# A change to a kernel

A Trainium2 kernel in Tile for eight cores. Each change is traced through the code before it is run; then its result is given, and at the end why.

## The inputs

From the reference program:

~~~python
kernel_name = 'mk_adj_resnorm_d1_adj_r2_b3974e'
_drawn_inputs = setup_float32
def setup_float32(seed: int=0):
    np.random.seed(seed)
    _w = jnp.asarray
    def _rec_inputs():
        import jax
        import jax.numpy as jnp
        _gk = jax.random.key(0)
        x = -0.0002928 + 1 * jax.random.normal(jax.random.fold_in(_gk, 1), (2048, 512), jnp.float32)
        _w = (1.0 + jnp.arange(2048, dtype=jnp.float32)) ** (-0.5)
        _w = _w / _w.mean()
        _pij = jnp.clip(0.00195312 * _w[:, None] * _w[None, :], 0.0, 1.0)
        _a = jax.random.uniform(jax.random.fold_in(_gk, 2), (2048, 2048)) < _pij
        _af = _a.astype(jnp.float32)
        adj = _af
        return (x, adj)
    x, adj = _rec_inputs()
    def _L0_gnn_setup():
        import jax, jax.numpy as jnp
        import numpy as np
        N = 2048
        D_IN = 512
        H = 16
        DH = D_IN // H
        ALPHA = 0.2
        MASK_VAL = -65500.0
        key = jax.random.key(0)
        ks = jax.random.split(key, 7)
        x = jax.random.normal(ks[0], (N, D_IN), dtype=jnp.float32)
        adj = jax.random.randint(ks[1], (N, N), 0, 2).astype(jnp.float32)
        s = 1.0 / np.sqrt(D_IN)
        W_seq = jax.random.normal(ks[2], (D_IN, D_IN), dtype=jnp.float32) * s
        a1 = jax.random.normal(ks[3], (DH,), dtype=jnp.float32) / np.sqrt(DH)
        a2 = jax.random.normal(ks[4], (DH,), dtype=jnp.float32) / np.sqrt(DH)
        W_out = jax.random.normal(ks[5], (D_IN, D_IN), dtype=jnp.float32) * s
        b_out = jax.random.normal(ks[6], (D_IN,), dtype=jnp.float32) * 0.01
        return {'x': x, 'adj': adj, 'W_seq': W_seq, 'a1': a1, 'a2': a2, 'W_out': W_out, 'b_out': b_out}
    _L0_gnn_all = _L0_gnn_setup()
    _L0_gnn_in = {k: v for k, v in _L0_gnn_all.items() if k in ('W_seq', 'a1', 'a2', 'W_out', 'b_out')}
    del _L0_gnn_all
    return {'x': x, 'adj': adj, 'L0_gnn_W_seq': _L0_gnn_in['W_seq'], 'L0_gnn_a1': _L0_gnn_in['a1'], 'L0_gnn_a2': _L0_gnn_in['a2'], 'L0_gnn_W_out': _L0_gnn_in['W_out'], 'L0_gnn_b_out': _L0_gnn_in['b_out']}
def setup_float32(seed=0):
    import zlib
    import numpy as np
    out = dict(_drawn_inputs(seed))
    spreads = {}
    factors = {'L0_gnn_b_out': 7.183}
    for name, (base, spread) in spreads.items():
        noise = np.random.default_rng([zlib.crc32(name.encode()), seed]).standard_normal(out[name].shape)
        drawn = base * np.exp(spread * noise) if base else spread * noise
        out[name] = jnp.asarray(drawn.astype(out[name].dtype))
    for name, factor in factors.items():
        out[name] = (out[name] * factor).astype(out[name].dtype)
    return out
def setup_inputs():
    return {k: jnp.asarray(v).astype(jnp.bfloat16) for k, v in setup_float32(0).items()}
~~~

## The kernel

This version passes the check below.

~~~python
import concourse.bass as bass
import concourse.tile as tile
from concourse import mybir
from concourse.libnrt import PhysicalAddress, get_dma_mask_from_physical, logical_to_physical_core_id
from concourse.masks import make_identity
A = mybir.AluOpType
ACT = mybir.ActivationFunctionType
AX = mybir.AxisListType
ET = mybir.EngineType
BF = mybir.dt.bfloat16
F32 = mybir.dt.float32
G8 = [list(range(8))]
NJ = 16
NI = 16
W33 = 33
W67 = 67
BANKS = ((0, 6), (6, 11), (11, 16))
NACT = (0, 0, 1, 1, 1, 1, 1, 1, 1, 2, 1, 2, 1, 2, 2, 1)
HALF = 5
def bank(it):
    b = 0 if it < 6 else 1 if it < 11 else 2
    return b, it - BANKS[b][0]
def input_shard_spec():
    return {"L0_gnn_W_seq": (None, ("core_a", "core_b", "hbm"))}
def kernel(tc, ins, outs):
    nc = tc.nc
    x, adj = ins["x"], ins["adj"]
    out = outs[0]
    with (
        tc.sbuf_pool(name="const", bufs=1) as cp,
        tc.sbuf_pool(name="keep", bufs=1) as kp,
    ):
        w = cp.tile([128, 4, 64], BF, name="w")
        nc.scalar.dma_start(out=w[:], in_=ins["L0_gnn_W_seq"].rearrange("(k p) c -> p k c", p=128))
        a12 = cp.tile([128, 2, 32], BF, name="a12")
        nc.scalar.dma_start(out=a12[:, 0, :], in_=ins["L0_gnn_a1"][:].partition_broadcast(128))
        nc.scalar.dma_start(out=a12[:, 1, :], in_=ins["L0_gnn_a2"][:].partition_broadcast(128))
        nc.scalar.preload_act_table_set("natural_log_exp_and_others")
        wo = kp.tile([128, 4, 512], BF, name="wo")
        bo = cp.tile([1, 512], BF, name="bo")
        xn = kp.tile([128, 2, 512], BF, name="xn")
        hid = kp.tile([128, NI, 64], BF, name="hid")
        hall = kp.tile([128, 2, 8, 64], BF, name="hall")
        ones = cp.tile([128, 256], BF, name="ones")
        nc.vector.memset(ones[:], 1.0)
        ident = cp.tile([128, 128], BF, name="ident")
        make_identity(nc, ident[:])
        eps = cp.tile([128, 1], F32, name="eps")
        nc.gpsimd.memset(eps[:], 1e-5)
        with (
            tc.sbuf_pool(name="big", bufs=1) as bp,
            tc.sbuf_pool(name="mm", bufs=6) as mpool,
            tc.sbuf_pool(name="pm", bufs=3) as ppool,
            tc.psum_pool(name="work", bufs=2) as wk,
        ):
            xT = bp.tile([128, 4, 2048], BF, name="xT")
            aT = bp.tile([128, NJ, 2048], BF, name="aT")
            ih_ = [slice(0, 1024), slice(1024, 2048)]
            for k in range(0, 4, 2):
                nc.sync.dma_start_transpose(xT[:, k:k + 2, ih_[0]], x[ih_[0], k * 128:(k + 2) * 128])
            nc.sync.dma_start_transpose(aT[:, 0:2, ih_[0]], adj[ih_[0], 0:256])
            for k in range(0, 4, 2):
                nc.sync.dma_start_transpose(xT[:, k:k + 2, ih_[1]], x[ih_[1], k * 128:(k + 2) * 128])
            nc.sync.dma_start_transpose(aT[:, 0:2, ih_[1]], adj[ih_[1], 0:256])
            for c in range(2, NJ, 2):
                nc.sync.dma_start_transpose(aT[:, c:c + 2, :], adj[:, c * 128:(c + 2) * 128])
            nc.sync.dma_start(out=wo[:], in_=ins["L0_gnn_W_out"].rearrange("(k p) c -> p k c", p=128))
            nc.sync.dma_start(out=bo[:], in_=ins["L0_gnn_b_out"][None, :])
            pid = nc.sync.partition_id()
            nc.sync.dma_start(out=xn[:], in_=x[bass.ds(pid * 256, 256), :].rearrange("(g p) f -> p g f", p=128))
            wa = cp.tile([128, 4, 4], BF, name="wa")
            prod = cp.tile([128, 2, 8, 32], F32, name="prod")
            waf = cp.tile([128, 2, 8], F32, name="waf")
            wv = w[:].rearrange("p k (h d) -> p (k h) d", d=32)
            for s in range(2):
                eng = nc.vector if s == 0 else nc.gpsimd
                eng.tensor_tensor(
                    out=prod[:, s], in0=wv, in1=a12[:, s, None, :].to_broadcast([128, 8, 32]), op=A.mult)
            for s in range(2):
                nc.vector.tensor_reduce(out=waf[:, s], in_=prod[:, s], axis=AX.X, op=A.add)
                nc.vector.tensor_copy(
                    out=wa[:, :, s * 2:(s + 1) * 2], in_=waf[:, s].rearrange("p (k h) -> p k h", h=2))
            R = bp.tile([128, 2, 2, 1024], BF, name="R")
            G = [cp.tile([128, 8, 2], F32, name=f"G{i}") for i in range(2)]
            nG = [cp.tile([128, 8, 2], F32, name=f"nG{i}") for i in range(2)]
            Fx = [cp.tile([128, 8, 2], F32, name=f"F{i}") for i in range(2)]
            VF = [bp.tile([128, 4, 2, W33], BF, name=f"VF{i}") for i in range(4)]
            VE = [bp.tile([128, 4, W67], BF, name=f"VE{i}") for i in range(4)]
            for q in range(4):
                nc.gpsimd.memset(VE[q][:, :, 0], 1.0)
            smax = cp.tile([128, 2], F32, name="smax")
            cu = cp.tile([128, 2 * W33], BF, name="cu")
            em = cp.tile([128, NI], F32, name="em")
            Us = bp.tile([128, NI, 2 * W33], BF, name="Us")
            rec = cp.tile([128, NI, 2], F32, name="rec")
            Ms, Ps = {}, {}
            def keyside_mm(ps, i, ks):
                for k in ks:
                    for c in range(8):
                        nc.tensor.matmul(ps[:, c, :], xT[:, k, (i * 8 + c) * 128:(i * 8 + c + 1) * 128], wa[:, k, :],
                                         start=(k == 0 and c == 0), stop=(k == 3), skip_group_check=True)
            def keyside_act(ps, i):
                nc.scalar.activation(out=G[i][:], in_=ps[:, :, 2:4], func=ACT.Exp, scale=0.8)
                nc.scalar.activation(out=Fx[i][:], in_=ps[:, :, 2:4], func=ACT.Exp, scale=0.2)
                nc.gpsimd.tensor_scalar(out=nG[i][:], in0=G[i][:], scalar1=-1.0, scalar2=None, op0=A.mult)
            def keyside_max(ps, i):
                nc.vector.tensor_reduce(out=smax[:, i:i + 1], in_=ps[:], axis=AX.XY, op=A.max,
                                        apply_absolute_value=True)
            def values_mm(pv, q):
                for c in range(4):
                    for k in range(4):
                        nc.tensor.matmul(pv[:, c].rearrange("p h d -> p (h d)"),
                                         xT[:, k, (q * 4 + c) * 128:(q * 4 + c + 1) * 128], w[:, k, :],
                                         start=(k == 0), stop=(k == 3))
            def values_dve(pv, q):
                fs = Fx[q // 2][:, (q % 2) * 4:(q % 2) * 4 + 4, :]
                nc.vector.tensor_tensor(out=VF[q][:, :, :, 0:32], in0=pv[:],
                                        in1=fs[:, :, :, None].to_broadcast([128, 4, 2, 32]), op=A.mult)
            def values_pool(q):
                sl = slice((q % 2) * 4, (q % 2) * 4 + 4)
                nc.gpsimd.tensor_copy(out=VF[q][:, :, :, 32], in_=Fx[q // 2][:, sl, :])
                nc.gpsimd.tensor_tensor(out=VE[q][:, :, 1:].rearrange("p c (h w) -> p c h w", w=W33), in0=VF[q][:],
                                        in1=G[q // 2][:, sl, :, None].to_broadcast([128, 4, 2, W33]), op=A.mult)
            def new_m(c):
                if c not in Ms:
                    Ms[c] = mpool.tile([128, 2, 2, 1024], BF, name="M")
                return Ms[c]
            def new_p(c):
                if c not in Ps:
                    Ps[c] = ppool.tile([128, 2, 2, 1024], BF, name="P")
                return Ps[c]
            def max_op(c, h, halves):
                M = new_m(c)
                o = M[:, :, h, :] if len(halves) == 2 else M[:, halves[0], h, :]
                r = R[:, :, h, :] if len(halves) == 2 else R[:, halves[0], h, :]
                if h < NACT[c]:
                    nc.scalar.activation(out=o, in_=r, func=ACT.Relu, bias=nG[c // 8][:, c % 8, h:h + 1], scale=1.0)
                else:
                    nc.vector.tensor_scalar(out=o, in0=r, scalar1=G[c // 8][:, c % 8, h:h + 1], scalar2=None, op0=A.max)
            def max_act(c, halves=(0, 1)):
                for h in range(NACT[c]):
                    max_op(c, h, halves)
            def max_dve(c, halves=(0, 1)):
                for h in (1, 0):
                    if h >= NACT[c]:
                        max_op(c, h, halves)
            def mask(eng, c, ih, hs):
                a, b = hs[0], hs[-1] + 1
                if b - a == 1:
                    eng.tensor_tensor(out=new_p(c)[:, ih, a, :], in0=Ms[c][:, ih, a, :], in1=aT[:, c, ih_[ih]], op=A.mult)
                else:
                    eng.tensor_tensor(out=new_p(c)[:, ih, a:b], in0=Ms[c][:, ih, a:b],
                                      in1=aT[:, c, None, ih_[ih]].to_broadcast([128, 2, 1024]), op=A.mult)
            RQ = [(1, 0), (1, 1), (0, 0), (0, 1)]
            def r_mm(rps, ih, n, ks):
                h, f = RQ[n]
                o = ih * 1024 + f * 512
                for k in ks:
                    nc.tensor.matmul(rps[n][:], wa[:, k, h:h + 1].to_broadcast([128, 128]), xT[:, k, o:o + 512],
                                     start=(k == 0), stop=(k == 3))
            def r_exp(rps, ih, n):
                h, f = RQ[n]
                nc.scalar.activation(out=R[:, ih, h, f * 512:(f + 1) * 512], in_=rps[n][:], func=ACT.Exp, scale=-0.8)
            with tc.manual_schedule(engines={ET.PE, ET.DVE, ET.Activation, ET.Pool}):
                with tc.psum_pool(name="pro", bufs=6) as pro:
                    dm = pro.tile([128, 512], F32, name="pp")
                    for _ in range(18):
                        nc.tensor.matmul(dm[:, 0:256], ones[:, 0:128], ones[:], start=True, stop=True)
                    rps = [pro.tile([128, 512], F32, name="pp") for _ in range(4)]
                    kps = wk.tile([128, 8, 4], F32, name="wkps")
                    for ks in ((0, 1), (2, 3)):
                        r_mm(rps, 0, 0, ks)
                        r_mm(rps, 0, 1, ks)
                        keyside_mm(kps, 0, ks)
                    for n in (2, 3):
                        r_mm(rps, 0, n, range(4))
                    r_exp(rps, 0, 0)
                    r_exp(rps, 0, 1)
                    keyside_act(kps, 0)
                    r_exp(rps, 0, 2)
                    r_exp(rps, 0, 3)
                    pv = wk.tile([128, 4, 2, 32], F32, name="wkps")
                    values_mm(pv, 0)
                    max_op(0, 1, (0,))
                    mask(nc.gpsimd, 0, 0, (1,))
                    keyside_max(kps, 0)
                    for c in range(1, HALF):
                        max_op(c, 1, (0,))
                    mask(nc.gpsimd, 1, 0, (1,))
                    max_op(0, 0, (0,))
                    max_op(1, 0, (0,))
                    mask(nc.vector, 0, 0, (0,))
                    values_dve(pv, 0)
                    values_pool(0)
                    mask(nc.vector, 1, 0, (0,))
                    for c in range(2, HALF):
                        max_act(c, (0,))
                    rps = [pro.tile([128, 512], F32, name="pp") for _ in range(4)]
                    kps1 = wk.tile([128, 8, 4], F32, name="wkps")
                    for n in range(4):
                        r_mm(rps, 1, n, (0, 1))
                    keyside_mm(kps1, 1, (0, 1))
                    for n in range(4):
                        r_mm(rps, 1, n, (2, 3))
                    keyside_mm(kps1, 1, (2, 3))
                    for n in range(4):
                        r_exp(rps, 1, n)
                    keyside_act(kps1, 1)
                with tc.psum_pool(name="acc", bufs=1, reuse_waits="tile") as accp:
                    Uacc = [accp.tile([128, n - m, 2, W33], F32, name=f"U{i}") for i, (m, n) in enumerate(BANKS)]
                    Aacc = [accp.tile([128, n - m, W67], F32, name=f"A{i}") for i, (m, n) in enumerate(BANKS)]
                    Ah = [a[:, :, 1:].rearrange("p i (h w) -> p i h w", w=W33) for a in Aacc]
                    def adj_ve(c):
                        n = 1 + NACT[c] * W33
                        rhs = VE[c // 4][:, c % 4, 0:n] if n > 1 else ones[:, 0:1]
                        for it in range(NI):
                            b, o = bank(it)
                            nc.tensor.matmul(Aacc[b][:, o, 0:n], aT[:, c, it * 128:(it + 1) * 128],
                                             rhs, start=(c == 0 and o == 0), stop=False, skip_group_check=True)
                    def acc_mm(acc, src, c, its, first):
                        for it in its:
                            b, o = bank(it)
                            for h in range(2):
                                nc.tensor.matmul(acc[b][:, o, h, :],
                                                 src[c][:, it // 8, h, (it % 8) * 128:(it % 8 + 1) * 128],
                                                 VF[c // 4][:, c % 4, h, :], start=(first and o == 0 and h == 0),
                                                 stop=False, skip_group_check=True)
                    def u_mm(c):
                        acc_mm(Uacc, Ms, c, range(NI), c == 0)
                    def a_mm(c):
                        acc_mm(Ah, Ps, c, range(NI), False)
                    for c in range(NJ):
                        last = c == NJ - 1
                        if c < 10:
                            adj_ve(c)
                        elif c < 13:
                            adj_ve(2 * c - 10)
                            adj_ve(2 * c - 9)
                        if c == 0:
                            for e in range(HALF):
                                max_op(e, 1, (1,))
                            for e in range(2):
                                max_op(e, 0, (1,))
                            for e in range(2, HALF):
                                max_act(e, (1,))
                            keyside_max(kps1, 1)
                        for e in (c + 1,) if c < 11 else (12, 13) if c == 11 else (14, 15) if c == 12 else ():
                            if e >= HALF:
                                max_act(e)
                                max_dve(e)
                        if c < NJ - 1:
                            mask(nc.gpsimd, c, 1, (1,))
                        if c >= 2:
                            mask(nc.vector, c, 0, (0, 1))
                        if c == 12:
                            for b, (m, n) in enumerate(BANKS):
                                nc.vector.tensor_scalar(out=em[:, m:n], in0=Aacc[b][:, :, 0], scalar1=0.0,
                                                        scalar2=None, op0=A.is_equal)
                        mask(nc.vector, c, 1, (0,) if c < NJ - 1 else (0, 1))
                        if c in (1, 4, 6):
                            q = (1, 4, 6).index(c) + 1
                            pv = wk.tile([128, 4, 2, 32], F32, name="wkps")
                            values_mm(pv, q)
                            values_dve(pv, q)
                            values_pool(q)
                        if c < 13:
                            u_mm(c)
                        elif c == 13:
                            u_mm(13)
                            u_mm(14)
                        if c >= 1:
                            a_mm(c - 1)
                        if c == 13:
                            u_mm(15)
                        if c == 9:
                            cps = wk.tile([128, 2 * W33], F32, name="wkps")
                            order = [j for j in sorted(range(NJ), key=lambda j: -NACT[j]) if NACT[j]]
                            for j in order:
                                n = NACT[j] * W33
                                nc.tensor.matmul(cps[:, 0:n], ones[:, 0:128], VE[j // 4][:, j % 4, 1:1 + n],
                                                 start=(j == order[0]), stop=(j == order[-1]), skip_group_check=True)
                        if c == 10:
                            nc.gpsimd.memset(hall[:, 0, 0, 0:1], 0.0)
                        if c == 11:
                            nc.vector.tensor_scalar(out=cu[:], in0=cps[:], scalar1=1.0 / 64, scalar2=None, op0=A.mult)
                            nc.vector.scalar_tensor_tensor(out=cu[64:128], in0=cps[64:128], scalar=1.0 / 64,
                                                           in1=cu[64:128], op0=A.mult, op1=A.subtract)
                        if c == 12:
                            for it in range(NI):
                                b, o = bank(it)
                                nc.tensor.matmul(Uacc[b][:, o].rearrange("p h d -> p (h d)"), ones[:, 0:128], cu[:],
                                                 start=False, stop=False, skip_group_check=True)
                    for it in range(NI):
                        b, o = bank(it)
                        nc.scalar.activation(out=Us[:, it, :], in_=Uacc[b][:, o].rearrange("p h w -> p (h w)"),
                                             func=ACT.Copy, scale=em[:, it:it + 1])
                    for it in range(NI):
                        b, o = bank(it)
                        nc.tensor.matmul(Aacc[b][:, o, 1:], ident[:], Us[:, it, :],
                                         start=False, stop=False, skip_group_check=True)
                    acc_mm(Ah, Ps, NJ - 1, range(NI), False)
                    for b, (m, n) in enumerate(BANKS):
                        nc.vector.reciprocal(out=rec[:, m:n], in_=Ah[b][:, :, :, 32])
                        nc.vector.tensor_tensor(out=hid[:, m:n].rearrange("p i (h d) -> p i h d", d=32),
                                                in0=Ah[b][:, :, :, 0:32],
                                                in1=rec[:, m:n, :, None].to_broadcast([128, n - m, 2, 32]), op=A.mult)
        with (
            tc.sbuf_pool(name="tail", bufs=1, reuse_waits="tile") as bp,
            tc.psum_pool(name="fin", bufs=1, reuse_waits="tile") as dp_,
        ):
            yo = [bp.tile([128, 512], BF, name=f"yo{g}") for g in range(2)]
            po = [[dp_.tile([128, 256], F32, name=f"po{g}{f}") for f in range(2)] for g in range(2)]
            cs = [slice(0, 256), slice(256, 512)]
            for g in range(2):
                for f in range(2):
                    nc.tensor.matmul(po[g][f][:], ones[0:1, 0:128], bo[:, cs[f]], start=True, stop=False)
            dm2 = dp_.tile([128, 256], F32, name="dm2")
            for _ in range(18):
                nc.tensor.matmul(dm2[:], ones[:, 0:128], ones[:], start=True, stop=True)
            with tc.collective(replica_groups=G8, shared_outs=[hall[:]], sems=1) as cc:
                inc = cc.remote_dma_broadcast_einops(hall[:], hid[:], remote_sem=cc.sems[0],
                                                     rearrange="R p (S g) f -> S p g R f", sizes={"g": 2})
                cc.wait_inc(cc.sems[0], 16, acquire=[hall[:]])
            pt = [dp_.tile([128, 4, 128], BF, name=f"pt{g}") for g in range(2)]
            hT = [bp.tile([128, 4, 128], BF, name=f"hT{g}") for g in range(2)]
            t = [bp.tile([128, 512], F32, name=f"t{g}") for g in range(2)]
            y = [bp.tile([128, 512], F32, name=f"y{g}") for g in range(2)]
            st = [bp.tile([128, 2, 6], F32, name=f"st{g}") for g in range(2)]
            mv = [bp.tile([128, 2], F32, name=f"mv{g}") for g in range(2)]
            rs = [bp.tile([128, 1], F32, name=f"rs{g}") for g in range(2)]
            def expo(g, f):
                nc.scalar.activation(out=t[g][:, cs[f]], in_=po[g][f][:], func=ACT.Exp)
            def relu_x(g, f):
                nc.vector.scalar_tensor_tensor(out=y[g][:, cs[f]], in0=po[g][f][:], scalar=0.0, in1=xn[:, g, cs[f]],
                                               op0=A.max, op1=A.add)
            def elu(g, f):
                nc.vector.scalar_tensor_tensor(out=y[g][:, cs[f]], in0=t[g][:, cs[f]], scalar=1.0, in1=y[g][:, cs[f]],
                                               op0=A.min, op1=A.add)
            def stats(g, f):
                nc.vector.bn_stats(out=st[g][:, f, :], in_=y[g][:, cs[f]])
            def aggr(g):
                nc.vector.bn_aggr(out=mv[g][:], in_=st[g][:])
            def rstd(g):
                nc.scalar.activation(out=rs[g][:], in_=mv[g][:, 1:2], func=ACT.Ln, bias=eps[:], scale=1.0)
                nc.scalar.activation(out=rs[g][:], in_=rs[g][:], func=ACT.Exp, scale=-0.5)
            def norm(g):
                nc.vector.tensor_scalar(out=yo[g][:], in0=y[g][:], scalar1=mv[g][:, 0:1], scalar2=rs[g][:],
                                        op0=A.subtract, op1=A.mult)
            with tc.manual_schedule(engines={ET.DVE, ET.Activation, ET.PE}):
                for g in range(2):
                    for k in range(4):
                        nc.tensor.transpose(pt[g][:, k, :], hall[:, g, 2 * k:2 * k + 2, :].rearrange("p r f -> p (r f)"), ident[:])
                nc.vector.tensor_copy(out=hT[0][:], in_=pt[0][:])
                nc.scalar.copy(out=hT[1][:], in_=pt[1][:])
                for g in range(2):
                    for f in range(2):
                        for k in range(4):
                            nc.tensor.matmul(po[g][f][:], hT[g][:, k, :], wo[:, k, cs[f]], start=False,
                                             stop=(k == 3))
                for g in range(2):
                    for f in range(2):
                        expo(g, f)
                def block(g, last):
                    relu_x(g, 0)
                    relu_x(g, 1)
                    if last:
                        norm(0)
                    elu(g, 0)
                    elu(g, 1)
                    stats(g, 0)
                    stats(g, 1)
                    aggr(g)
                    rstd(g)
                block(0, False)
                block(1, True)
                norm(1)
            ev = [bp.tile([128, 8, 512], BF, name=f"ev{g}") for g in range(2)]
            ov = out.rearrange("(r g p) f -> g p r f", g=2, r=8)
            parts = [(0, slice(0, 64)), (0, slice(64, 128)), (1, slice(0, 64)), (1, slice(64, 128))]
            with tc.collective(replica_groups=G8, shared_outs=[ev[0][:], ev[1][:]], sems=4) as cc:
                for arm in tc.SwitchCoreId([ET.Pool, ET.SP], n=128):
                    rank = arm.logical % 8
                    if rank:
                        dp = logical_to_physical_core_id(arm.logical - rank, 0)
                        dst = PhysicalAddress.from_phys(dp)
                        mask = get_dma_mask_from_physical(int(arm) % 128, dp)
                        for n, (g, ps) in enumerate(parts):
                            cc.remote_dma(ev[g][ps, rank, :], yo[g][ps, :], remote_sem=cc.sems[n], pid=dst.pnc,
                                          routing_id=dst.rid, dma_engine_mask=mask)
                    else:
                        cc.wait_entry_barrier(synchronizes=[ev[0][:], ev[1][:]])
                        tot = sum(
                            bin(get_dma_mask_from_physical(
                                logical_to_physical_core_id(arm.logical + r, 0), int(arm) % 128)).count("1")
                            for r in range(1, 8))
                        for n, (g, ps) in enumerate(parts):
                            if n % 2 == 0:
                                nc.sync.dma_start(out=ov[g][:, 0, :], in_=yo[g][:])
                            cc.wait_inc(cc.sems[n], tot, acquire=[ev[g][ps]])
                            nc.sync.dma_start(out=ov[g][ps, 1:8, :], in_=ev[g][ps, 1:8, :])
~~~

## The check

Each version is built for the chip and then run in the instruction-level simulator with its race detector on. The run must end, and the outputs must be finite and agree with the reference within bounds. A version can fail by a data race, a semaphore race, a deadlock, NaN or inf, wrong values, a read of memory that it has not written, or a refusal by the build. The simulator fills memory that was never written with NaN and refuses most reads of bytes that still belong to an earlier tile. Tile gives a tile its slot at its first write; tiles of one tag take their slots in the order in which the code first writes them, while other ready work may be reordered; a deadlock over slots is found when the kernel is built.

## Change 1, to the kernel above

~~~diff
--- before.py
+++ after.py
@@ -50,7 +50,7 @@
         with (
             tc.sbuf_pool(name="big", bufs=1) as bp,
             tc.sbuf_pool(name="mm", bufs=6) as mpool,
-            tc.sbuf_pool(name="pm", bufs=3) as ppool,
+            tc.sbuf_pool(name="pm", bufs=4) as ppool,
             tc.psum_pool(name="work", bufs=2) as wk,
         ):
             xT = bp.tile([128, 4, 2048], BF, name="xT")
@@ -225,10 +225,11 @@
                                                  src[c][:, it // 8, h, (it % 8) * 128:(it % 8 + 1) * 128],
                                                  VF[c // 4][:, c % 4, h, :], start=(first and o == 0 and h == 0),
                                                  stop=False, skip_group_check=True)
-                    def u_mm(c):
-                        acc_mm(Uacc, Ms, c, range(NI), c == 0)
-                    def a_mm(c):
-                        acc_mm(Ah, Ps, c, range(NI), False)
+                    half = [range(NI // 2), range(NI // 2, NI)]
+                    def u_mm(c, its=range(NI)):
+                        acc_mm(Uacc, Ms, c, its, c == 0)
+                    def a_mm(c, its=range(NI)):
+                        acc_mm(Ah, Ps, c, its, False)
                     for c in range(NJ):
                         last = c == NJ - 1
                         if c < 10:
@@ -236,6 +237,11 @@
                         elif c < 13:
                             adj_ve(2 * c - 10)
                             adj_ve(2 * c - 9)
+                        if c == 0:
+                            for e in range(HALF):
+                                u_mm(e, half[0])
+                            for e in range(2):
+                                a_mm(e, half[0])
                         if c == 0:
                             for e in range(HALF):
                                 max_op(e, 1, (1,))
@@ -263,13 +269,15 @@
                             values_mm(pv, q)
                             values_dve(pv, q)
                             values_pool(q)
-                        if c < 13:
+                        if c < HALF:
+                            u_mm(c, half[1])
+                        elif c < 13:
                             u_mm(c)
                         elif c == 13:
                             u_mm(13)
                             u_mm(14)
                         if c >= 1:
-                            a_mm(c - 1)
+                            a_mm(c - 1, half[1] if c <= 2 else range(NI))
                         if c == 13:
                             u_mm(15)
                         if c == 9:
~~~

### Trace

1. The diff, hunk by hunk.
   - Pool `pm` goes from `bufs=3` to `bufs=4`. This touches tag `P`, `[128, 2, 2, 1024]` BF.
   - `u_mm` and `a_mm` gain an `its` argument, and `half` is `[range(8), range(8, 16)]`.
   - A new block at `c == 0` runs `u_mm(e, half[0])` for e = 0..4 and `a_mm(e, half[0])` for e = 0, 1. It reads `Ms`, `Ps` and `VF`, and writes `Uacc` and `Aacc`.
   - At the loop's end, `u_mm(c, half[1])` runs for c < 5, and `a_mm(c - 1, half[1])` runs for c = 1, 2.

2. Space. One P slot is 2·2·1024·2 = 8192 B per partition.
   - xT 16384, aT 65536, M 6·8192 = 49152, P 32768 and R 8192 give 172032.
   - VF 2112, VE 2144 and Us 2112 bring that to 178400.
   - The `keep` tiles are 4096 + 2048 + 2048 + 2048 = 10240, and the `const` tiles are a little over 5 KiB.
   - The total is near 194000 B. The Trainium skill's SBUF page gives about 208 KiB usable on trn2, which is 212992 B. About 18 KiB remains, so the slot fits.

3. Is every (chunk, row tile) pair still counted exactly once?
   - For U, chunks 0..4 get its 0..7 in the new block and its 8..15 at c = 0..4. Chunks 5..12 get all sixteen at their own c. Chunks 13 and 14, then 15, come at c = 13.
   - For A, chunks 0 and 1 get its 0..7 early, and its 8..15 at c = 1 and c = 2. At c = 3, `a_mm(2, range(NI))` is whole, and later ones are unchanged up to the final `acc_mm(Ah, Ps, NJ - 1, ...)`.
   - Nothing is doubled or lost.

4. Does splitting chunk 0 break the start flags in `Uacc`? `start=(first and o == 0 and h == 0)` is true for chunk 0 at it = 0, 6 and 11.
   - In the new block it = 0 opens bank 0 and it = 6 opens bank 1. Its 7 is written there with the bit clear, so it overwrites. Chunks 1..4 on its 0..7 then add.
   - At the end of c = 0, `u_mm(0, half[1])` visits its 8, 9, 10 of bank 1. Those columns were cleared by the start at it = 6 and not yet written, so they overwrite. It = 11 opens bank 2, which no early matmul touched.
   - The PSUM page says that a start clears the bits over the whole bank and the quadrants written. No second start lands in banks 0 or 1, and matmuls complete in program order. The sums survive.

5. Start flags in `Aacc`. `adj_ve(0)` precedes the new block and starts at o == 0 of all three banks with n = 1, since `NACT[0]` is 0. It writes column 0 of each row tile. The early `a_mm(0, half[0])` then writes columns 1.. of its 0..7 with bits clear and overwrites; `a_mm(1, half[0])` adds. Closed by `adj_ve(c)` standing above the block.

6. Are the M halves read early already written? `src[c][:, it // 8, h, ...]` with it in 0..7 reads index 0 only.
   - h = 1: `max_op(0, 1, (0,))`, then `max_op(c, 1, (0,))` for c = 1..4.
   - h = 0: `max_op(0, 0, (0,))` and `max_op(1, 0, (0,))`, then `max_act(c, (0,))` for c = 2..4. `NACT` is 1 for each of those, so h = 0 is written by the scalar engine.
   - All ten pieces have a writer in the prologue.

7. Are the P halves for e = 0, 1 written? `mask(nc.gpsimd, 0, 0, (1,))` and `mask(nc.gpsimd, 1, 0, (1,))` write h = 1. `mask(nc.vector, 0, 0, (0,))` and `mask(nc.vector, 1, 0, (0,))` write h = 0. Both are in the prologue. Stopping at e < 2 matches, because P of chunk 2 is first written at c = 2.

8. The moving operand is `VF[c // 4][:, c % 4, h, :]`. Which `VF` tiles do e = 0..4 name?
   - e = 0, 1, 2, 3 give `VF[0]` at positions 0..3. Its columns 0..31 come from `values_dve(pv, 0)` and column 32 from `values_pool(0)`, both in the prologue.
   - e = 4 gives 4 // 4 = 1, so `VF[1][:, 0, h, :]`.
   - The prologue calls only q = 0. The sole writer of `VF[1]` is the block `if c in (1, 4, 6):` with `q = (1, 4, 6).index(c) + 1`, so q = 1 runs at c = 1, after the new block.

9. Is there another write that fills `VF[1]` first? `nc.gpsimd.memset(VE[q][:, :, 0], 1.0)` covers `VE`, not `VF`. No memset names `VF`. In the version before, chunk 4 was read at c = 4, three trips after q = 1. The new `u_mm(4, half[0])` issues sixteen matmuls, eight row tiles by two heads, on bytes with no earlier writer.

10. Can reordering save it? The region is under `manual_schedule` with `ET.PE` in its set, so these matmuls stand in the tensor queue before `values_mm(pv, 1)`. `values_dve(pv, 1)` needs the output of `values_mm(pv, 1)`, which is behind them in the same queue. The write cannot precede the read on any schedule. Since the write is later in the code, it is a write after a read rather than a dependence that the matmul would wait on. Were the read made to wait for the tile's slot, the same ordering would instead be a cycle; the printed lines do not show that treatment.

11. Remaining places: the P rotation. Four slots hold P 0..3. P 4 needs P 0's readers, whose last is `a_mm(0, half[1])` at c = 1, ahead of P 4's first mask at c = 4. For M, chunk 6 takes chunk 0's slot, last read at c = 0 by `u_mm(0, half[1])` and the masks, ahead of `max_act(6)` at c = 5. Neither rotation closes a cycle.

12. Weighing. Flags, counts, space and slots hold. One fault remains and is certain on every schedule: `u_mm(4, half[0])` reads `VF[1]` before `values_dve(pv, 1)` and `values_pool(1)` have written it. The forecast is a refused read of unwritten memory, met before any wrong number could reach an output. A slot deadlock at build is the less likely form of the same fault.

Verdict before the run: it reads memory that it has not written, or goes out of bounds (chance of passing: 3 in 100).

### Result

The version read memory that it had not written, or went out of bounds.

~~~text
concourse.bass_interp.WorkerFailure: Worker process crashed during simulation: 1 (exit code 1), 2 (exit code 1), 3 (exit code 1), 4 (exit code 1), 5 (exit code 1), 6 (exit code 1), 7 (exit code 1), 8 (exit code 1)
Worker 1 raised RuntimeError: Attempt to read data for sbuf tensor VF1_169 (id: 29) accessed memory that's uninitialized
(The other workers' errors are in this exception's `raised`, and on stderr.)
~~~

## Trying a fix

Step 8 of the trace found this. The message's VF1_169 is `VF[1]`, which `u_mm(4, half[0])` reads at c = 0, before q = 1 writes it at c = 1. A repair leaves chunk 4 whole at c = 4, so the early loop and its `half[1]` counterpart both stop at four chunks.

~~~diff
--- before.py
+++ after.py
@@ -239,5 +239,5 @@
                             adj_ve(2 * c - 9)
                         if c == 0:
-                            for e in range(HALF):
+                            for e in range(HALF - 1):
                                 u_mm(e, half[0])
                             for e in range(2):
@@ -270,5 +270,5 @@
                             values_dve(pv, q)
                             values_pool(q)
-                        if c < HALF:
+                        if c < HALF - 1:
                             u_mm(c, half[1])
                         elif c < 13:
~~~

Early chunks 0..3 name only `VF[0]`, complete in the prologue. Chunk 4 falls to `elif c < 13` and gets all sixteen row tiles once, after q = 1. The start flags of chunk 0 and the four P slots are untouched, and the failing version was built, so space and slots held. What remains is a fault hidden behind the first read, such as an accumulator bank reused too early; each early operand has a prologue writer, so that risk looks small. Chance of passing: 92 in 100.

The patched version passed the check.

The run confirms the patched version in the check; it was not run on a chip. The patch cures the fault by removing the early read, with no added order. It gives up chunk 4's early matmuls on row tiles 0..7. Running the q = 1 value block before the early loop is another place to mend and would keep them, untested. Neither hunk was run alone.

## Why change 1 failed

The rule is from the code: a value tile covers four chunks, and the prologue fills only the first such tile. Before the change, chunk 4 was first multiplied at its own trip, when its value tile was complete.

A chip would meet the same fault (not run): stale bytes would add into `Uacc` for row tiles 0..7, and no later matmul redoes them. `scale=em[:, it:it + 1]` keeps finite sums only in rows whose adjacency count is zero; a stale NaN would spread regardless of that scale.

The trace in hindsight. The forecast was right, and by the right cause. Step 8 decided it, and step 9 excluded another writer. The result settles the doubt that step 10 left open: the read was not turned into a slot cycle at build, since the program reached the simulator and was refused there. The space total near 194000 B, the ten written M pieces and the sixteen early matmuls on chunk 4 hold when recounted. The start flags of steps 4 and 5, the half coverage of step 3 and the P rotation of step 11 stand in the patched version too, except that chunk 4 there takes all its row tiles at c = 4.

To carry over. When matmuls are moved earlier, map every operand, the moving one included, through its index arithmetic to a tile, and find that tile's first write; a bound taken from one operand (`HALF` for M) need not suit another (four chunks per `VF` tile).
